# A change to a kernel

A Trainium2 kernel in Tile for eight cores. Each change is traced through the code before it is run; then its result is given, and at the end why.

## The inputs

From the reference program:

~~~python
kernel_name = 'mk_adj_preln_d4_adj_128_4bd874'
~~~

The reference program's inputs, by name, type and shape, before any split over the cores:

~~~text
x: bfloat16 [32, 512, 128]
adj: bfloat16 [512, 512]
L0_gnn_W: bfloat16 [2, 128, 128]
L0_gnn_e: bfloat16 [1, 256]
L0_gnn_bias: bfloat16 [128]
L1_gnn_Theta1: bfloat16 [640, 128]
L1_gnn_bias: bfloat16 [128]
L2_gnn_psi_w: bfloat16 [128, 128]
L2_gnn_psi_b: bfloat16 [128]
L2_gnn_phi1_w: bfloat16 [256, 128]
L2_gnn_phi1_b: bfloat16 [128]
L2_gnn_phi2_w: bfloat16 [128, 128]
L2_gnn_phi2_b: bfloat16 [128]
L3_gnn_q: bfloat16 [128, 128]
L3_gnn_k: bfloat16 [128, 128]
L3_gnn_v: bfloat16 [128, 128]
~~~

## The kernel

This version passes the check below.

~~~python
from contextlib import ExitStack
import concourse.bass as bass
import concourse.tile as tile
from concourse import mybir
from concourse.libnrt import PhysicalAddress, get_dma_mask_from_physical, logical_to_physical_core_id
BF = mybir.dt.bfloat16
F32 = mybir.dt.float32
I32 = mybir.dt.int32
ALU = mybir.AluOpType
ACT = mybir.ActivationFunctionType
AX = mybir.AxisListType
ENG = mybir.EngineType
NB = 4
NT = 4
P = 128
N = 512
EPS = 1e-5
BIG = float(2 ** 53)
ORDER = """
W2_0:-:A:- m0:-:V:- W2_1:-:V:- m1:-:V:- W2_3:-:A:- m2:-:V:- W2_2:-:A:- m3:-:V:- pc:0:P:1 em:-:V:- exc:-:V:-
pc:1:P:2 gva:-:G:- mq3:-:V:- mq2:-:A:- tot:-:P:3 mq1:-:V:- fill:18:P:4 th5:-:V:- hr:0:V:- mq0:-:A:- Wd:-:G:-
Hs1:-:G:- Hs4:-:V:- sq0:1:A:- Hs2:-:V:- pc:2:P:4 Hs3:-:V:- phwd:0:P:5 sq0:0:A:- Hs0:-:V:- phw1:0:P:6 rowc:-:V:-
pv0:1:P:7 RT2:-:G:- fill:3:P:0 sq0:2:A:- pv0:0:P:0 pc:3:P:3 RT0:-:V:- RT1:-:G:- lv0:1:A:- lv0:0:A:- hr:2:V:-
pv0:2:P:1 sq0:3:A:- ms0_0:-:P:7 ms1_0:-:P:0 rs0:1:G:- RT3:-:V:- hr:3:A:- ms0_1:-:P:- gvb:-:V:- ms0_2:-:P:-
lv0:2:V:- RTB:-:V:- hr:1:A:- psl:-:P:4 gvc:-:V:- ms0_3:-:P:- rs0:0:G:- pV0:-:P:1 tgt:-:V:- sc0:-:V:- bf:-:G:-
DW:-:G:- pV1:-:P:3 hwd:0:A:- mx0:-:V:- C0:-:V:- rs0:2:G:- phwd:2:P:2 Ee0:-:A:- pS0a:-:P:4 mx1:-:V:- pms:-:A:-
pS1a:-:P:5 hw1:0:V:- phwd:3:P:7 Ee1:-:A:- Tq:-:G:- ptr:-:P:1 ed:-:V:- hwd:2:A:- tot1:-:V:- phwd:1:P:6 tot2:-:V:-
pb:-:P:3 ms1_1:-:P:- rec:-:V:- hwd:1:V:- ms1_2:-:P:- eek:-:A:- ms1_3:-:P:- phi2c:-:G:- wk:-:V:- phw1:3:P:2
b2c:-:V:- sc1:-:V:- pS3a:-:P:6 Rw0:-:A:- phw1:1:P:3 Rw1:-:A:- pS0b:-:P:- pS3b:-:P:- hw1:1:A:- C1:-:V:-
pS1b:-:P:- pS2a:-:P:1 pS2b:-:P:- pS0c:-:P:- pS2c:-:P:- ST0:-:V:- pS1c:-:P:- ST2:-:A:- pS3c:-:P:- pv0:3:P:0
ST1:-:V:- phw1:2:P:3 Db0:-:G:- S0:1:P:4 ST3:-:V:- S0:0:P:1 Db2:-:G:- S1:0:P:- Db1:-:G:- S1:1:P:- lv0:3:V:-
hw1:2:V:- S2:1:P:- Db3:-:G:- S3:1:P:- rs0:3:G:- S2:0:P:- Sd:1:P:- S3:0:P:- xb:1:V:- S0:2:P:5 S1:2:P:- hwd:3:A:-
Sd:0:P:- hw1:3:V:- jm:1:P:- qkT0:-:P:6 S2:2:P:- xb:0:V:- sqa:1:A:- S0:3:P:0 S1:3:P:- qkT:-:V:- pva:1:P:3
hra:1:V:- jm:0:P:- lva:1:A:- S2:3:P:- sqa:0:A:- S3:3:P:- rsa:1:G:- Sd:3:P:- hra:0:A:- M0:-:P:2 S3:2:P:- xb:3:V:-
Sd:2:P:- pva:0:P:7 pba:1:P:6 M:-:V:- jm:3:P:- lva:0:V:- ha:1:V:- fill:7:P:3 rsa:0:G:- sqa:3:A:- xb:2:V:-
pz:1:P:3 pq0:1:P:2 z:1:A:- hra:3:V:- pva:3:P:7 pba:0:P:6 jm:2:P:- lva:3:V:- ha:0:V:- pq1:1:P:- hra:2:A:-
rsa:3:G:- sqa:2:A:- pr0:1:P:3 q:1:V:- pz:0:P:7 pba:3:P:6 z:0:V:- pva:2:P:2 pr1:1:P:- lva:2:V:- ha:3:V:-
rsa:2:G:- pq0:0:P:7 r1:1:A:- pq1:0:P:- open:-:G:- xr:1:G:- pba:2:P:2 q:0:A:- pr0:0:P:6 ha:2:V:- cen:1:P:-
pz:3:P:3 sqb:1:A:- pr1:0:P:- z:3:A:- hrb:1:V:- pvb:1:P:7 pq0:3:P:2 r1:0:V:- lvb:1:A:- pq1:3:P:- rsb:1:G:-
cen:0:P:- q:3:A:- xr:0:G:- pz:2:P:3 pr0:3:P:7 hrb:0:A:- z:2:V:- pq0:2:P:6 pbb:1:P:2 sqb:0:A:- pr1:3:P:- hb:1:V:-
pvb:0:P:3 pf:1:P:2 r1:3:A:- lvb:0:V:- pq1:2:P:- f:1:V:- rsb:0:G:- py:1:P:3 xr:3:G:- q:2:V:- ps0:1:P:7 y:1:A:-
pr0:2:P:2 cen:3:P:- pbb:0:P:6 sqb:3:A:- ps1:1:P:- hb:0:V:- hrb:3:A:- pf:0:P:3 r2:1:A:- pvb:3:P:6 pr1:2:P:-
lvb:3:V:- f:0:A:- rsb:3:G:- phi2:1:P:- r1:2:V:- py:0:P:6 sqc:1:A:- px:1:P:7 y:0:A:- cen:2:P:- xr:2:G:- xt:1:V:-
pbb:3:P:3 hrc:1:A:- pvc:1:P:2 ps0:0:P:6 lvc:1:V:- hb:3:V:- ps1:0:P:- sqb:2:A:- rsc:1:G:- hrb:2:V:- pf:3:P:7
r2:0:A:- pvb:2:P:2 pbc:1:P:4 lvb:2:V:- fill:3:P:3 f:3:A:- hc:1:V:- rsb:2:G:- px:0:P:3 phi2:0:P:- xt:0:V:-
pg:1:P:2 sqc:0:A:- py:3:P:6 ps0:3:P:7 g:1:V:- hrc:0:A:- pbb:2:P:4 pvc:0:P:3 y:3:V:- sc00:1:P:2 lvc:0:A:-
sc01:1:P:1 rsc:0:G:- hb:2:V:- th00:1:A:- sc10:1:P:3 ps1:3:P:- th01:1:A:- th10:1:A:- pf:2:P:6 ex0:1:A:- r2:3:V:-
pbc:0:P:2 pu:1:P:4 sc11:1:P:1 hc:0:V:- f:2:A:- phi2:3:P:- mu0:1:G:- px:3:P:3 hv:1:V:- sqc:3:A:- py:2:P:7
xt:3:V:- pg:0:P:2 th11:1:A:- pvc:3:P:6 pu:0:P:4 g:0:A:- lvc:3:V:- y:2:V:- ps0:2:P:1 ex1:1:A:- sc11:0:P:3
hrc:3:V:- rsc:3:G:- sc10:0:P:6 U0:1:P:2 hv:0:V:- th10:0:A:- sc01:0:P:7 mu1:1:G:- th11:0:A:- ot0:1:V:- sc00:0:P:0
pbc:3:P:6 th01:0:A:- ps1:2:P:- hc:3:V:- th00:0:A:- ex1:0:A:- pu:3:P:4 r2:2:V:- pg:3:P:3 U1:1:P:2 ex0:0:A:-
g:3:V:- mu1:0:G:- phi2:2:P:- px:2:P:7 ot1:1:V:- send:1:G:- sqc:2:A:- sc10:3:P:6 xt:2:V:- sc11:3:P:0 hrc:2:A:-
pvc:2:P:1 sc00:3:P:3 mu0:0:V:- th10:3:A:- sc01:3:P:2 fill:1:P:7 lvc:2:A:- U1:0:P:7 hv:3:V:- th01:3:A:- rsc:2:G:-
U0:0:P:5 th00:3:A:- ot1:0:V:- fill:7:P:6 th11:3:A:- ot0:0:V:- send:0:G:- ex0:3:A:- pbc:2:P:6 fill:14:P:1
hc:2:V:- ex1:3:A:- mu0:3:V:- pg:2:P:1 pu:2:P:2 g:2:A:- U0:3:P:4 mu1:3:V:- hv:2:A:- sc00:2:P:3 ot0:3:V:-
sc10:2:P:7 th00:2:A:- U1:3:P:0 th10:2:A:- sc11:2:P:5 ot1:3:V:- send:3:G:- sc01:2:P:6 th11:2:A:- fill:41:P:1
th01:2:A:- ex1:2:A:- ex0:2:A:- mu1:2:V:- U1:2:P:1 mu0:2:V:- fill:4:P:2 ot1:2:V:- sendh1:2:G:- U0:2:P:2 ot0:2:V:-
sendh0:2:G:-
""".split()
def input_shard_spec():
    return {"x": (("core_a", "core_b", "hbm"), None, None)}
def kernel(tc, ins, outs):
    nc = tc.nc
    out = outs[0]
    groups = [list(range(8))]
    PE, V, S, G = nc.tensor, nc.vector, nc.scalar, nc.gpsimd
    def mm(o, l, r, start=False, stop=True):
        return PE.matmul(o, l, r, start=start, stop=stop, skip_group_check=True)
    with (
        tc.tile_pool(name="const", bufs=1) as cp,
        tc.tile_pool(name="banks", bufs=1, space=bass.MemoryType.PSUM) as pp,
    ):
        def ct(shape, dt, name):
            return cp.tile(shape, dt, name=name)
        nc.scalar.preload_act_table_set("exp_and_others")
        adj = ct([P, NT, N], BF, "adj")
        adj_src = ins["adj"][:, :].rearrange("(p t) j -> p t j", t=NT)
        xT = ct([P, NB, N], BF, "xT")
        adjT = ct([P, NT, N], BF, "adjT")
        e_row, e_col = ct([1, 256], BF, "e_row"), ct([P, 2], BF, "e_col")
        W, Th = ct([P, 2, P], BF, "W"), ct([P, 5, P], BF, "Th")
        nc.sync.dma_start(out=adj[:, 0:2, :], in_=adj_src[:, 0:2, :])
        nc.scalar.dma_start(out=adj[:, 2:4, :], in_=adj_src[:, 2:4, :])
        nc.scalar.dma_start(out=e_row[:], in_=ins["L0_gnn_e"][:, :])
        nc.scalar.dma_start(out=e_col[:], in_=ins["L0_gnn_e"][0, :].rearrange("(k p) -> p k", p=P))
        for b in range(NB):
            nc.sync.dma_start_transpose(out=xT[:, b:b + 1, :], in_=ins["x"][b, :, :])
            if b == 1:
                nc.sync.dma_start(out=W[:], in_=ins["L0_gnn_W"][:, :, :].rearrange("k f g -> f k g"))
        vecs = ct([P, 5], BF, "vecs")
        for i, n in enumerate(("L1_gnn_bias", "L2_gnn_psi_b", "L2_gnn_phi1_b", "L2_gnn_phi2_b", "L0_gnn_bias")):
            nc.sync.dma_start(out=vecs[:, i:i + 1], in_=ins[n][:].unsqueeze(1))
        psi = ct([P, P], BF, "psi")
        nc.sync.dma_start(out=psi[:], in_=ins["L2_gnn_psi_w"][:, :])
        phi2 = ct([P, P], BF, "phi2")
        nc.sync.dma_start(out=phi2[:], in_=ins["L2_gnn_phi2_w"][:, :])
        phi1 = ct([P, 2, P], BF, "phi1")
        nc.sync.dma_start(out=phi1[:], in_=ins["L2_gnn_phi1_w"][:, :].rearrange("(k f) g -> f k g", f=P))
        nc.sync.dma_start(out=Th[:], in_=ins["L1_gnn_Theta1"][:, :].rearrange("(m f) g -> f m g", f=P))
        qkv = ct([P, 3, P], BF, "qkv")
        for i, n in enumerate(("L3_gnn_q", "L3_gnn_k", "L3_gnn_v")):
            nc.sync.dma_start(out=qkv[:, i, :], in_=ins[n][:, :])
        b2b = ct([P, P], BF, "b2b")
        nc.sync.dma_start(out=b2b[:], in_=ins["L2_gnn_phi2_b"][:].unsqueeze(0).to_broadcast([P, P]))
        def halves(t):
            return t[:].rearrange("p a n -> p (a n)").rearrange("p (i t n) -> p i t n", i=2, t=NT)
        for t in range(NT):
            nc.sync.dma_start_transpose(out=halves(adjT)[:, t // 2, :, (t % 2) * P:(t % 2 + 1) * P],
                                        in_=ins["adj"][t::NT, :])
        onesb = ct([P, N], BF, "onesb")
        V.memset(onesb[:], 1.0)
        onesf = ct([P, P], F32, "onesf")
        V.memset(onesf[:], 1.0)
        iok_i = ct([P, 256], I32, "iok_i")
        G.iota(iok_i[:], pattern=[[1, 256]], base=0, channel_multiplier=0)
        tri = ct([P, P], F32, "tri")
        G.affine_select(out=tri[:], in_=onesf[:], compare_op=ALU.is_gt, fill=0.0, base=0,
                        pattern=[[1, P]], channel_multiplier=-1)
        ident = ct([P, P], BF, "ident")
        G.affine_select(out=ident[:], in_=onesb[:, :P], compare_op=ALU.is_equal, fill=0.0, base=0,
                        pattern=[[-1, P]], channel_multiplier=1)
        iok = ct([P, 256], BF, "iok")
        G.tensor_copy(iok[:], iok_i[:])
        jm = ct([P, P], BF, "jm")
        V.memset(jm[:], -1.0 / P)
        jp = ct([P, P], BF, "jp")
        V.memset(jp[:], 1.0 / P)
        cen = ct([P, P], BF, "cen")
        G.tensor_tensor(out=cen[:], in0=ident[:], in1=jm[:], op=ALU.add)
        iop_i = ct([P, 2], I32, "iop_i")
        G.iota(iop_i[:], pattern=[[P, 2]], base=1, channel_multiplier=1)
        iop = ct([P, 2], F32, "iop")
        G.tensor_copy(iop[:], iop_i[:])
        capc = ct([P, 2], F32, "capc")
        G.memset(capc[:], 1.0e6)
        G.affine_select(out=capc[:, 1:2], in_=capc[:, 1:2], compare_op=ALU.not_equal, fill=-1.0, base=-(P - 1),
                        pattern=[[0, 1]], channel_multiplier=1)
        bigr = ct([1, P], BF, "bigr")
        V.memset(bigr[:], -BIG)
        epst = ct([P, 1], F32, "epst")
        V.memset(epst[:], EPS)
        mhalf = ct([P, NT], F32, "mhalf")
        V.memset(mhalf[:], -0.5)
        exc = ct([P, 5], F32, "exc")
        V.memset(exc[:, 0:1], 0.0)
        hv = [ct([P, NT, P + 1], BF, f"hv{b}") for b in range(NB)]
        for b in range(NB):
            G.memset(hv[b][:, :, P:P + 1], 1.0)
        warm = pp.tile([P, N], F32, name="k0")
        for i in range(8):
            mm(warm[:], onesb[:, 0:P], onesb[:], start=True)
        def bt(shape, dt, name):
            return [ct(shape, dt, f"{name}{b}") for b in range(NB)]
        R = {}
        h_, sq, lv, rs0 = bt([P, N], BF, "h"), bt([P, N], BF, "sq"), bt([P, NT], F32, "lv"), bt([P, NT], F32, "rs0")
        rs_ = bt([P, NT], BF, "rs")
        qf, zz = bt([P, NT, P], BF, "qf"), bt([P, NT, P], BF, "zz")
        hw1, hwd = bt([P, NT, P], BF, "hw1"), bt([P, NT, P], BF, "hwd")
        xb, r1, xr, r2 = (bt([P, N], BF, n) for n in ("xb", "r1", "xr", "r2"))
        xt, th, ex, ot = bt([P, NT, P], F32, "xt"), bt([P, NT, N], F32, "th"), bt([P, NT, N], BF, "ex"), bt([P, NT, P], BF, "ot")
        every = bt([P, 7, NT * P], BF, "every")
        rin, hr = bt([P, NT], F32, "rin"), bt([P, N], BF, "hr")
        mq, m = ex[0], ex[1]
        RT, RTB = (ex[2][:, 2 * i:2 * i + 2, :].rearrange("p a (c k) -> p (a c) k", k=256) for i in range(2))
        C, Rw = (ex[3][:, 2 * i:2 * i + 2, :] for i in range(2))
        sc = [th[0][:, 2 + i, :] for i in range(2)]
        Ee = th[1][:, 2, :].rearrange("p (k c) -> p k c", k=2)
        Hs = th[2][:, 2:4, :].rearrange("p a c -> p (a c)").bitcast(BF)[:, 0:1280].rearrange("p (t k) -> p t k", t=5)
        W2, ST = (ct([P, NT, N], BF, n) for n in ("W2", "ST"))
        Db, DW = (ct([P, NT, P], BF, n) for n in ("Db", "DW"))
        cnt, rc_, em, val = (ct([P, NT], F32, n) for n in ("cnt", "rc_", "em", "val"))
        th5, xs, rowc = ct([P, 5], F32, "th5"), ct([P, NT], F32, "xs"), ct([P, NT, 3], BF, "rowc")
        tgt, ext, cap, nmx, ed, sm, eek, tot, wk = (
            ct([P, 2], F32, n) for n in ("tgt", "ext", "cap", "nmx", "ed", "sm", "eek", "tot", "wk"))
        Wd, phi2c, M = (ct([P, P], BF, n) for n in ("Wd", "phi2c", "M"))
        b2c, pm = (ct([P, 1], F32, n) for n in ("b2c", "pm"))
        scr = ct([P, P], F32, "scr")
        Tq, t24 = ct([P, 3, P], BF, "Tq"), ct([P, P], F32, "t24")
        bf = ct([P, 5], F32, "bf")
        qkT = ct([P, 2 * P], BF, "qkT")
        B = {}
        def flat(t):
            return t[:].rearrange("p t f -> p (t f)")
        def bank(o, b, k, name=None):
            B[name or o, b] = pp.tile([P, N], F32, name=f"k{k}")
            return B[name or o, b]
        def evac(e, out, in_, bias=None, relu=False):
            if e is S:
                if bias is None:
                    S.activation(out, in_, ACT.Relu if relu else ACT.Copy)
                else:
                    S.activation(out, in_, ACT.Relu if relu else ACT.Identity, bias=bias)
            elif relu:
                if bias is None:
                    V.tensor_scalar(out=out, in0=in_, scalar1=0.0, scalar2=None, op0=ALU.max)
                else:
                    V.tensor_scalar(out=out, in0=in_, scalar1=bias, scalar2=0.0, op0=ALU.add, op1=ALU.max)
            elif bias is not None:
                V.tensor_scalar(out=out, in0=in_, scalar1=bias, scalar2=None, op0=ALU.add)
            else:
                V.tensor_copy(out, in_)
        def tok(o, lhs, w, start=True):
            for t in range(NT):
                mm(o[:, t * P:(t + 1) * P], lhs[:, t::NT], w, start=(start and t == 0))
        steps = {}
        def step(*names):
            def reg(f):
                for i, n in enumerate(names):
                    steps[n] = (f, i)
                return f
            return reg
        @step("m0", "m1", "m2", "m3")
        def _(e, b, k, t):
            e.tensor_scalar(out=m[:, t, :], in0=adj[:, t, :], scalar1=0.0, scalar2=0.0,
                            op0=ALU.is_gt, op1=ALU.add, accum_out=cnt[:, t:t + 1])
        @step("exc")
        def _(e, b, k, i):
            e.tensor_tensor_scan(out=exc[:, 1:5], data0=onesf[:, 0:NT], data1=cnt[:], initial=0.0,
                                 op0=ALU.mult, op1=ALU.add)
        @step("tot")
        def _(e, b, k, i):
            mm(bank("pst", b, k)[:, 0:5], tri[:], exc[:, 4:5].to_broadcast([P, 5]), start=True)
        @step("th5")
        def _(e, b, k, i):
            e.tensor_tensor(out=th5[:], in0=B["pst", b][:, 0:5], in1=exc[:], op=ALU.add)
        @step("Hs0", "Hs1", "Hs2", "Hs3", "Hs4")
        def _(e, b, k, t):
            if t < NT:
                e.tensor_scalar(out=Hs[:, t, :], in0=iok[:], scalar1=th5[:, t:t + 1], scalar2=None, op0=ALU.is_ge)
            else:
                e.tensor_scalar(out=Hs[:, t, :], in0=iok[:], scalar1=th5[:, t:t + 1], scalar2=-1.0,
                                op0=ALU.is_ge, op1=ALU.mult)
        @step("RT0", "RT1", "RT2", "RT3")
        def _(e, b, k, t):
            e.tensor_tensor(out=RT[:, t, :], in0=Hs[:, t, :], in1=Hs[:, t + 1, :],
                            op=ALU.subtract if t < NT - 1 else ALU.add)
        @step(*[f"ms{kt}_{t}" for kt in range(2) for t in range(NT)])
        def _(e, b, k, i):
            kt, t = divmod(i, NT)
            if t == 0:
                bank(f"ms{kt}", b, k)
            mm(B[f"ms{kt}", b][:], RT[:, t, kt * P:(kt + 1) * P], m[:, t, :], start=(t == 0), stop=(t == NT - 1))
        @step("RTB")
        def _(e, b, k, i):
            if e is S:
                S.activation(RTB, RT, ACT.Copy, scale=BIG)
            else:
                e.tensor_scalar(out=RTB, in0=RT, scalar1=BIG, scalar2=None, op0=ALU.mult)
        @step("rowc")
        def _(e, b, k, i):
            e.tensor_scalar(out=rowc[:, :, 0], in0=th5[:, 0:NT], scalar1=255.0, scalar2=None, op0=ALU.min)
            e.tensor_scalar(out=xs[:], in0=th5[:, 1:5], scalar1=-256.0, scalar2=0.0, op0=ALU.add, op1=ALU.max)
            e.tensor_scalar(out=rowc[:, :, 1], in0=xs[:], scalar1=256.0, scalar2=None, op0=ALU.min)
            e.tensor_scalar(out=xs[:], in0=xs[:], scalar1=-256.0, scalar2=0.0, op0=ALU.add, op1=ALU.max)
            e.tensor_scalar(out=rowc[:, :, 2], in0=xs[:], scalar1=256.0, scalar2=None, op0=ALU.min)
        @step("psl")
        def _(e, b, k, i):
            o = bank("psl", b, k)
            for kt in range(2):
                for t in range(NT):
                    mm(o[:, kt * 4:kt * 4 + 3], RT[:, t, kt * P:(kt + 1) * P], rowc[:, t, :],
                       start=(kt == 0 and t == 0), stop=(kt == 1 and t == NT - 1))
        @step("tgt")
        def _(e, b, k, i):
            o = B["psl", b][:, 0:8].rearrange("p (k c) -> p k c", c=4)
            e.tensor_tensor(out=tgt[:], in0=iop[:], in1=o[:, :, 0], op=ALU.subtract)
            e.tensor_reduce(out=ext[:], in_=o[:, :, 1:3], axis=AX.X, op=ALU.add)
            e.tensor_tensor(out=cap[:], in0=tgt[:], in1=capc[:], op=ALU.add)
        @step("pV0", "pV1")
        def _(e, b, k, kt):
            o = bank(f"pV{kt}", b, k)[:, 0:256]
            for t in range(NT):
                mm(o, RT[:, t, kt * P:(kt + 1) * P], RTB[:, t, :], start=(t == 0), stop=False)
            mm(o, onesb[0:1, 0:P], bigr[:, 0:1].to_broadcast([1, 256]), stop=False)
            mm(o, onesb[0:1, 0:P], e_row[:])
        @step("mx0", "mx1")
        def _(e, b, k, kt):
            e.tensor_reduce(out=nmx[:, kt:kt + 1], in_=B[f"pV{kt}", b][:, 0:256], axis=AX.X, op=ALU.max, negate=True)
        @step("Ee0", "Ee1")
        def _(e, b, k, kt):
            e.activation(Ee[:, kt, :], B[f"pV{kt}", b][:, 0:256], ACT.Exp, bias=nmx[:, kt:kt + 1],
                         accum_out=sm[:, kt:kt + 1])
        @step("ed")
        def _(e, b, k, i):
            e.tensor_tensor(out=ed[:], in0=e_col[:], in1=nmx[:], op=ALU.add)
            e.tensor_scalar(out=ed[:], in0=ed[:], scalar1=0.0, scalar2=None, op0=ALU.min)
        @step("eek")
        def _(e, b, k, i):
            e.activation(eek[:], ed[:], ACT.Exp)
        @step("sc0", "sc1")
        def _(e, b, k, kt):
            c = cap[:, 1:2] if kt else capc[:, 0:1]
            e.tensor_tensor_scan(out=sc[kt], data0=c.to_broadcast([P, N]), data1=B[f"ms{kt}", b][:],
                                 initial=0.0, op0=ALU.min, op1=ALU.add)
        @step("C0", "C1")
        def _(e, b, k, kt):
            e.scalar_tensor_tensor(out=C[:, kt, :], in0=sc[kt], scalar=tgt[:, kt:kt + 1], in1=B[f"ms{kt}", b][:],
                                   op0=ALU.is_equal, op1=ALU.mult)
        @step("tot1")
        def _(e, b, k, i):
            e.tensor_tensor(out=tot[:], in0=ext[:], in1=Ee[:, :, 255], op=ALU.mult)
        @step("tot2")
        def _(e, b, k, i):
            e.tensor_tensor(out=tot[:], in0=tot[:], in1=sm[:], op=ALU.add)
        @step("rec")
        def _(e, b, k, i):
            e.reciprocal(wk[:], tot[:])
        @step("wk")
        def _(e, b, k, i):
            e.tensor_tensor(out=wk[:], in0=wk[:], in1=eek[:], op=ALU.mult)
        @step("ptr")
        def _(e, b, k, i):
            o = bank("ptr", b, k)[:].bitcast(BF)
            for kt in range(2):
                for t in range(NT):
                    PE.transpose(o[:, kt * N + t * P:kt * N + (t + 1) * P], RT[:, t, kt * P:(kt + 1) * P], ident[:])
        @step("Rw0", "Rw1")
        def _(e, b, k, kt):
            src = B["ptr", b][:].bitcast(BF)[:, kt * N:(kt + 1) * N]
            if e is S:
                S.activation(Rw[:, kt, :], src, ACT.Copy, scale=wk[:, kt:kt + 1])
            else:
                V.tensor_scalar(out=Rw[:, kt, :], in0=src, scalar1=wk[:, kt:kt + 1], scalar2=None, op0=ALU.mult)
        @step("gva")
        def _(e, b, k, i):
            e.tensor_scalar(out=rc_[:], in0=cnt[:], scalar1=1.0, scalar2=None, op0=ALU.max)
        @step("gvb")
        def _(e, b, k, i):
            e.reciprocal(rc_[:], rc_[:])
        @step("gvc")
        def _(e, b, k, i):
            e.scalar_tensor_tensor(out=val[:], in0=th5[:, 0:NT], scalar=256.0, in1=rc_[:], op0=ALU.is_ge, op1=ALU.mult)
            e.scalar_tensor_tensor(out=val[:], in0=cnt[:], scalar=0.0, in1=val[:], op0=ALU.is_equal, op1=ALU.max)
        @step("em")
        def _(e, b, k, i):
            e.tensor_scalar(out=em[:], in0=cnt[:], scalar1=0.0, scalar2=1.0 / N, op0=ALU.is_equal, op1=ALU.mult)
        @step("DW")
        def _(e, b, k, i):
            e.tensor_tensor(out=DW[:], in0=ident[:].unsqueeze(1).to_broadcast([P, NT, P]),
                            in1=val[:].unsqueeze(2).to_broadcast([P, NT, P]), op=ALU.mult)
        @step("mq0", "mq1", "mq2", "mq3")
        def _(e, b, k, t):
            if e is S:
                S.activation(mq[:, t, :], m[:, t, :], ACT.Identity, bias=em[:, t:t + 1])
            else:
                e.tensor_scalar(out=mq[:, t, :], in0=m[:, t, :], scalar1=em[:, t:t + 1], scalar2=None, op0=ALU.add)
        @step("pS0a", "pS1a", "pS2a", "pS3a")
        def _(e, b, k, j):
            o = bank(f"pS{j}", b, k)
            for t in range(NT):
                mm(o[:, t * P:(t + 1) * P], mq[:, t, j::NT], DW[:, t, :], start=(t == 0), stop=False)
        @step(*[f"pS{j}{c}" for c in "bc" for j in range(NT)])
        def _(e, b, k, i):
            kt, j = divmod(i, NT)
            mm(B[f"pS{j}", b][:], C[:, kt, j::NT], Rw[:, kt, :], stop=(kt == 1))
        @step("ST0", "ST1", "ST2", "ST3")
        def _(e, b, k, j):
            evac(e, ST[:, j, :], B[f"pS{j}", b][:])
        @step("Db0", "Db1", "Db2", "Db3")
        def _(e, b, k, j):
            e.tensor_tensor(out=Db[:, j, :], in0=ST[:, j, j * P:(j + 1) * P], in1=ident[:], op=ALU.mult)
        @step("Wd")
        def _(e, b, k, i):
            e.tensor_tensor(out=Wd[:], in0=W[:, 0, :], in1=W[:, 1, :], op=ALU.subtract)
        @step("Tq")
        def _(e, b, k, i):
            e.tensor_tensor(out=t24[:], in0=Th[:, 2, :], in1=Th[:, 4, :], op=ALU.add)
            e.tensor_tensor(out=Tq[:, 0, :], in0=t24[:], in1=t24[:], op=ALU.add)
            e.tensor_tensor(out=Tq[:, 1, :], in0=Th[:, 1, :], in1=Th[:, 3, :], op=ALU.add)
            e.tensor_tensor(out=Tq[:, 2, :], in0=Th[:, 0, :], in1=t24[:], op=ALU.subtract)
        @step("bf")
        def _(e, b, k, i):
            e.tensor_copy(bf[:], vecs[:])
        @step("pb")
        def _(e, b, k, i):
            mm(bank("pb", b, k)[:, 0:1], cen[:], vecs[:, 3:4], start=True)
        @step("b2c")
        def _(e, b, k, i):
            e.tensor_copy(b2c[:], B["pb", b][:, 0:1])
        @step("pms")
        def _(e, b, k, i):
            e.activation(scr[:], phi2[:], ACT.Copy, scale=1.0 / P, accum_out=pm[:])
        @step("phi2c")
        def _(e, b, k, i):
            e.tensor_scalar(out=phi2c[:], in0=phi2[:], scalar1=pm[:], scalar2=None, op0=ALU.subtract)
        @step("W2_0", "W2_1", "W2_2", "W2_3")
        def _(e, b, k, t):
            if e is S:
                S.activation(W2[:, t, :], adj[:, t, :], ACT.Square)
            else:
                e.tensor_tensor(out=W2[:, t, :], in0=adj[:, t, :], in1=adj[:, t, :], op=ALU.mult)
        @step("qkT0")
        def _(e, b, k, i):
            o = bank("qk", b, k)[:].bitcast(BF)
            PE.transpose(o[:, 0:P], qkv[:, 0, :], ident[:])
            PE.transpose(o[:, P:2 * P], qkv[:, 1, :], ident[:])
        @step("qkT")
        def _(e, b, k, i):
            evac(e, qkT[:], B["qk", b][:].bitcast(BF)[:, 0:2 * P])
        @step("M0")
        def _(e, b, k, i):
            mm(bank("M0", b, k)[:, 0:P], qkT[:, 0:P], qkT[:, P:2 * P], start=True)
        @step("M")
        def _(e, b, k, i):
            evac(e, M[:], B["M0", b][:, 0:P])
        @step("pc")
        def _(e, b, k, i):
            mm(bank("pc", b, k)[:], cen[:], xT[:, b, :], start=True)
        @step("sq0")
        def _(e, b, k, i):
            e.activation(sq[b][:], B["pc", b][:], ACT.Square)
        @step("hr")
        def _(e, b, k, i):
            evac(e, h_[b][:], B["pc", b][:], relu=True)
        @step("pv0", "pva", "pvb", "pvc")
        def _(e, b, k, i):
            o = bank(f"pv{'0abc'[i]}", b, k)
            for t in range(NT):
                mm(o[:, t:t + 1], sq[b][:, t::NT], jp[:, 0:1], start=(t == 0))
        @step("lv0", "lva", "lvb", "lvc")
        def _(e, b, k, i):
            src = B[f"pv{'0abc'[i]}", b][:, 0:NT]
            if e is S:
                S.activation(lv[b][:], src, ACT.Identity, bias=epst[:])
            else:
                V.tensor_scalar(out=lv[b][:], in0=src, scalar1=EPS, scalar2=None, op0=ALU.add)
        @step("rs0", "rsa", "rsb", "rsc")
        def _(e, b, k, i):
            e.tensor_tensor(out=(rs_[b] if i else rs0[b])[:], in0=lv[b][:], in1=mhalf[:], op=ALU.pow)
        @step("phw1", "phwd")
        def _(e, b, k, i):
            tok(bank(("phw1", "phwd")[i], b, k), h_[b], Wd[:] if i else W[:, 1, :])
        @step("hw1", "hwd")
        def _(e, b, k, i):
            src = B[("phw1", "phwd")[i], b]
            dst = (hw1, hwd)[i][b]
            if e is S:
                for t in range(NT):
                    S.activation(dst[:, t, :], src[:, t * P:(t + 1) * P], ACT.Copy, scale=rs0[b][:, t:t + 1])
            else:
                V.tensor_tensor(out=dst[:], in0=src[:].rearrange("p (t f) -> p t f", t=NT),
                                in1=rs0[b][:].unsqueeze(2).to_broadcast([P, NT, P]), op=ALU.mult)
        @step("S0", "S1", "S2", "S3")
        def _(e, b, k, j):
            if j == 0:
                R[b] = bank("R", b, k)
            mm(R[b][:].rearrange("f (p t) -> f t p", t=NT), hw1[b][:, j, :],
               ST[:, j, :].rearrange("j (t p) -> j t p", t=NT), start=(j == 0), stop=False)
        @step("Sd")
        def _(e, b, k, i):
            for t in range(NT):
                mm(R[b][:, t::NT], hwd[b][:, t, :], Db[:, t, :], stop=False)
        @step("xb")
        def _(e, b, k, i):
            e.scalar_tensor_tensor(out=xb[b][:], in0=R[b][:], scalar=bf[:, 4:5], in1=xT[:, b, :], op0=ALU.add, op1=ALU.add)
        @step("jm")
        def _(e, b, k, i):
            mm(R[b][:], cen[:], xb[b][:], start=True, stop=False)
        @step("sqa", "sqb", "sqc")
        def _(e, b, k, i):
            if i < 2:
                e.activation(sq[b][:], R[b][:], ACT.Square)
            else:
                e.activation(sq[b][:], R[b][:], ACT.Square, bias=b2c[:])
        @step("pba", "pbb", "pbc")
        def _(e, b, k, i):
            o = bank(f"pb{'abc'[i]}", b, k)
            for t in range(NT):
                mm(o[:, t::NT], rs_[b][:, t:t + 1].to_broadcast([P, P]), ident[:], start=(t == 0))
        @step("hra", "hrb", "hrc")
        def _(e, b, k, i):
            evac(e, hr[b][:], R[b][:], relu=True, bias=b2c[:] if i == 2 else None)
        @step("ha", "hb", "hc")
        def _(e, b, k, i):
            e.tensor_tensor(out=h_[b][:], in0=hr[b][:], in1=B[f"pb{'abc'[i]}", b][:], op=ALU.mult)
        @step("pz")
        def _(e, b, k, i):
            tok(bank("pz", b, k), h_[b], Tq[:, 0, :])
        @step("z")
        def _(e, b, k, i):
            evac(e, flat(zz[b]), B["pz", b][:])
        @step("pq0")
        def _(e, b, k, i):
            tok(bank("pq", b, k), h_[b], Tq[:, 1, :])
        @step("pq1")
        def _(e, b, k, i):
            for w in range(NT):
                for t in range(NT):
                    mm(B["pq", b][:, w * P:(w + 1) * P], adj[:, t, w::NT], zz[b][:, t, :])
        @step("q")
        def _(e, b, k, i):
            evac(e, flat(qf[b]), B["pq", b][:])
        @step("pr0")
        def _(e, b, k, i):
            mm(bank("pr", b, k)[:], Tq[:, 2, :], h_[b][:], start=True)
        @step("pr1")
        def _(e, b, k, i):
            for t in range(NT):
                mm(B["pr", b][:], qf[b][:, t, :], adj[:, t, :])
        @step("r1")
        def _(e, b, k, i):
            evac(e, r1[b][:], B["pr", b][:], bias=bf[:, 0:1], relu=True)
        @step("cen")
        def _(e, b, k, i):
            mm(R[b][:], cen[:], r1[b][:], stop=False)
        @step("xr")
        def _(e, b, k, i):
            e.tensor_tensor(out=xr[b][:], in0=xb[b][:], in1=r1[b][:], op=ALU.add)
        @step("pf")
        def _(e, b, k, i):
            mm(bank("pf", b, k)[:], psi[:], h_[b][:], start=True)
        @step("f")
        def _(e, b, k, i):
            evac(e, flat(qf[b]), B["pf", b][:], bias=bf[:, 1:2], relu=True)
        @step("py")
        def _(e, b, k, i):
            tok(bank("py", b, k), flat(qf[b]), phi1[:, 0, :])
        @step("y")
        def _(e, b, k, i):
            evac(e, flat(zz[b]), B["py", b][:])
        @step("ps0")
        def _(e, b, k, i):
            mm(bank("ps", b, k)[:], phi1[:, 1, :], h_[b][:], start=True)
        @step("ps1")
        def _(e, b, k, i):
            for t in range(NT):
                mm(B["ps", b][:], zz[b][:, t, :], W2[:, t, :])
        @step("r2")
        def _(e, b, k, i):
            evac(e, r2[b][:], B["ps", b][:], bias=bf[:, 2:3], relu=True)
        @step("phi2")
        def _(e, b, k, i):
            mm(R[b][:], phi2c[:], r2[b][:])
        @step("pg")
        def _(e, b, k, i):
            mm(bank("pg", b, k)[:], M[:], h_[b][:], start=True)
        @step("g")
        def _(e, b, k, i):
            evac(e, flat(qf[b]), B["pg", b][:])
        @step("pu")
        def _(e, b, k, i):
            o = bank("pu", b, k)
            for t in range(NT):
                mm(o[:, t * P:(t + 1) * P], h_[b][:, t * P:(t + 1) * P], qkv[:, 2, :], start=(t == 0))
        @step("hv")
        def _(e, b, k, i):
            evac(e, hv[b][:, :, 0:P], B["pu", b][:].rearrange("p (t f) -> p t f", t=NT))
        @step("px")
        def _(e, b, k, i):
            px = bank("px", b, k)
            tok(px, xr[b], ident[:])
            tok(px, r2[b], phi2[:], start=False)
        @step("xt")
        def _(e, b, k, i):
            e.tensor_tensor(out=xt[b][:], in0=B["px", b][:].rearrange("p (t f) -> p t f", t=NT),
                            in1=b2b[:].unsqueeze(1).to_broadcast([P, NT, P]), op=ALU.add)
        @step("sc00", "sc01", "sc10", "sc11")
        def _(e, b, k, iu):
            i, u = divmod(iu, 2)
            o = bank(f"sc{i}{u}", b, k)
            g = flat(qf[b]).rearrange("f (p t) -> f t p", t=NT)[:, 2 * i:2 * i + 2, :]
            for t in range(2):
                mm(o[:, t * 256:(t + 1) * 256].rearrange("m (t p) -> m t p", t=2), h_[b][:, (2 * u + t) * P:(2 * u + t + 1) * P], g,
                   start=(t == 0))
        @step("th00", "th01", "th10", "th11")
        def _(e, b, k, iu):
            i, u = divmod(iu, 2)
            e.activation(halves(th[b])[:, i, 2 * u:2 * u + 2, :], B[f"sc{i}{u}", b][:].rearrange("m (t n) -> m t n", t=2),
                         ACT.Tanh, scale=1.0 / (8.0 * (P ** 0.5)))
        @step("ex0", "ex1")
        def _(e, b, k, i):
            e.activation(halves(ex[b])[:, i, :, :], halves(th[b])[:, i, :, :], ACT.Exp, scale=8.0)
        @step("mu0", "mu1")
        def _(e, b, k, i):
            e.tensor_tensor(out=halves(ex[b])[:, i, :, :], in0=halves(ex[b])[:, i, :, :], in1=halves(adjT)[:, i, :, :],
                            op=ALU.mult)
        @step("U0", "U1")
        def _(e, b, k, i):
            pu = bank(f"U{i}", b, k)
            for n2 in range(2):
                for t in range(NT):
                    mm(pu[:, n2 * 256:n2 * 256 + P + 1], halves(ex[b])[:, i, t, n2 * P:(n2 + 1) * P], hv[b][:, t, :],
                       start=(t == 0 and n2 == 0), stop=(t == NT - 1))
        @step("ot0", "ot1")
        def _(e, b, k, i):
            pu = B[f"U{i}", b]
            e.reciprocal(rin[b][:, 2 * i:2 * i + 2], pu[:].rearrange("p (n c) -> p n c", n=2)[:, :, P])
            for n2 in range(2):
                nt = i * 2 + n2
                e.scalar_tensor_tensor(out=ot[b][:, nt, :], in0=pu[:, n2 * 256:n2 * 256 + P],
                                       scalar=rin[b][:, nt:nt + 1], in1=xt[b][:, nt, :], op0=ALU.mult, op1=ALU.add)
        @step("sendh0", "sendh1", "send")
        def _(e, b, k, i):
            c = slice(0, NT) if i == 2 else slice(2 * i, 2 * i + 2)
            src = flat(ot[b]) if i == 2 else ot[b][:, c, :].rearrange("p t f -> p (t f)")
            w = slice(c.start * P, c.stop * P)
            sem = tcc.sems[len(sent)]
            arrivals = 0
            for r in range(1, 8):
                ps_, pd_ = (logical_to_physical_core_id(x, 0, trn_type="TRN2") for x in (r, 0))
                arrivals += bin(get_dma_mask_from_physical(ps_, pd_)).count("1")
            for arm in tc.SwitchCoreId([ENG.Pool, ENG.SP], n=256):
                me = arm.logical % 8
                root = PhysicalAddress.from_phys(
                    logical_to_physical_core_id(arm.logical - me, arm.node_id_4, trn_type="TRN2"))
                if me == 0:
                    if not sent:
                        tcc.wait_entry_barrier(synchronizes=[t[:] for t in every])
                    nc.sync.dma_start(out=out[b, :, :].rearrange("(p t) f -> p (t f)", t=NT)[:, w], in_=src)
                    tcc.wait_inc(sem, arrivals, acquire=[every[b][:, :, w]])
                    nc.sync.dma_start(
                        out=out.rearrange("(r b) (p t) f -> b p r (t f)", b=NB, t=NT)[b, :, 1:8, w],
                        in_=every[b][:, :, w])
                else:
                    tcc.remote_dma(every[b][:, me - 1, w], src, remote_sem=sem, pid=root.pnc,
                                   routing_id=root.rid,
                                   dma_engine_mask=get_dma_mask_from_physical(arm.pa.phys, root.phys))
            sent.append(b)
        sent = []
        engines = {"P": PE, "A": S, "V": V, "G": G}
        with ExitStack() as stack:
            stack.enter_context(tc.manual_schedule(engines={ENG.PE, ENG.Activation, ENG.DVE, ENG.Pool}))
            for entry in ORDER:
                name, b, e, k = entry.split(":")
                if name == "open":
                    tcc = stack.enter_context(
                        tc.collective(replica_groups=groups, shared_outs=[t[:] for t in every], sems=NB + 1))
                    continue
                if name == "fill":
                    w = pp.tile([P, N], F32, name=f"k{k}")
                    for c in range(0, int(b), N // P):
                        mm(w[:], onesb[:, 0:P], onesb[:], start=True) if int(b) - c >= N // P else mm(
                            w[:, 0:(int(b) - c) * P], onesb[:, 0:P], onesb[:, 0:(int(b) - c) * P], start=True)
                    continue
                b = None if b == "-" else int(b)
                f, i = steps[name]
                f(engines[e], b, None if k == "-" else int(k), i)
~~~

## The check

Each version is built for the chip and then run in the instruction-level simulator with its race detector on. The run must end, and the outputs must be finite and agree with the reference within bounds. A version can fail by a data race, a semaphore race, a deadlock, NaN or inf, wrong values, a read of memory that it has not written, or a refusal by the build. The simulator fills memory that was never written with NaN and refuses most reads of bytes that still belong to an earlier tile. Tile gives a tile its slot at its first write; tiles of one tag take their slots in the order in which the code first writes them, while other ready work may be reordered; a deadlock over slots is found when the kernel is built. The race detector takes semaphore waits and drains, with what follows from them, as order. Queue order serves between TensorE's matmuls and transposes, except in the row-tile case below; on another engine it does not order a compute instruction's write after an earlier compute instruction's read, whatever the distance. It also counts as data races, when nothing orders them, two engines on one PSUM bank and 32-partition quadrant, reads included; two matmuls from different row tiles of one tiling mode into one bank and quadrant; and two Pool instructions in which different Q7 cores both read or both write the same 16 partitions, the cores being counted from each operand's start partition. A wait on an engine's compute instruction covers its earlier compute instructions. Most reads of SBUF or PSUM bytes last written under another tensor's name are refused, padding included.

## Change 1, to the kernel above

~~~diff
--- before.py
+++ after.py
@@ -11,6 +11,7 @@
 AX = mybir.AxisListType
 ENG = mybir.EngineType
 NB = 4
+HALVED = 2
 NT = 4
 P = 128
 N = 512
@@ -157,8 +158,13 @@
         qf, zz = bt([P, NT, P], BF, "qf"), bt([P, NT, P], BF, "zz")
         hw1, hwd = bt([P, NT, P], BF, "hw1"), bt([P, NT, P], BF, "hwd")
         xb, r1, xr, r2 = (bt([P, N], BF, n) for n in ("xb", "r1", "xr", "r2"))
-        xt, th, ex, ot = bt([P, NT, P], F32, "xt"), bt([P, NT, N], F32, "th"), bt([P, NT, N], BF, "ex"), bt([P, NT, P], BF, "ot")
-        every = bt([P, 7, NT * P], BF, "every")
+        xt, th, ex = bt([P, NT, P], F32, "xt"), bt([P, NT, N], F32, "th"), bt([P, NT, N], BF, "ex")
+        sends = [x.split(":") for x in ORDER if x.startswith("send")]
+        pieces = {}
+        for x in sends:
+            pieces[int(x[1])] = [slice(0, 2), slice(2, NT)] if len(pieces) >= NB - HALVED else [slice(0, NT)]
+        every = {(b, c.start): ct([P, 7, (c.stop - c.start) * P], BF, f"every{b}_{c.start}") for b in pieces for c in pieces[b]}
+        ot = {(b, c.start): ct([P, c.stop - c.start, P], BF, f"ot{b}_{c.start}") for b in pieces for c in pieces[b]}
         rin, hr = bt([P, NT], F32, "rin"), bt([P, N], BF, "hr")
         mq, m = ex[0], ex[1]
         RT, RTB = (ex[2][:, 2 * i:2 * i + 2, :].rearrange("p a (c k) -> p (a c) k", k=256) for i in range(2))
@@ -169,7 +175,7 @@
         W2, ST = (ct([P, NT, N], BF, n) for n in ("W2", "ST"))
         Db, DW = (ct([P, NT, P], BF, n) for n in ("Db", "DW"))
         cnt, rc_, em, val = (ct([P, NT], F32, n) for n in ("cnt", "rc_", "em", "val"))
-        th5, xs, rowc = ct([P, 5], F32, "th5"), ct([P, NT], F32, "xs"), ct([P, NT, 3], BF, "rowc")
+        th5, xs, xs2, rowc = ct([P, 5], F32, "th5"), ct([P, NT], F32, "xs"), ct([P, NT], F32, "xs2"), ct([P, NT, 3], BF, "rowc")
         tgt, ext, cap, nmx, ed, sm, eek, tot, wk = (
             ct([P, 2], F32, n) for n in ("tgt", "ext", "cap", "nmx", "ed", "sm", "eek", "tot", "wk"))
         Wd, phi2c, M = (ct([P, P], BF, n) for n in ("Wd", "phi2c", "M"))
@@ -248,11 +254,11 @@
                 e.tensor_scalar(out=RTB, in0=RT, scalar1=BIG, scalar2=None, op0=ALU.mult)
         @step("rowc")
         def _(e, b, k, i):
+            e.tensor_scalar(out=xs[:], in0=th5[:, 1:5], scalar1=-256.0, scalar2=0.0, op0=ALU.add, op1=ALU.max)
+            e.tensor_scalar(out=xs2[:], in0=th5[:, 1:5], scalar1=-512.0, scalar2=0.0, op0=ALU.add, op1=ALU.max)
             e.tensor_scalar(out=rowc[:, :, 0], in0=th5[:, 0:NT], scalar1=255.0, scalar2=None, op0=ALU.min)
-            e.tensor_scalar(out=xs[:], in0=th5[:, 1:5], scalar1=-256.0, scalar2=0.0, op0=ALU.add, op1=ALU.max)
             e.tensor_scalar(out=rowc[:, :, 1], in0=xs[:], scalar1=256.0, scalar2=None, op0=ALU.min)
-            e.tensor_scalar(out=xs[:], in0=xs[:], scalar1=-256.0, scalar2=0.0, op0=ALU.add, op1=ALU.max)
-            e.tensor_scalar(out=rowc[:, :, 2], in0=xs[:], scalar1=256.0, scalar2=None, op0=ALU.min)
+            e.tensor_scalar(out=rowc[:, :, 2], in0=xs2[:], scalar1=256.0, scalar2=None, op0=ALU.min)
         @step("psl")
         def _(e, b, k, i):
             o = bank("psl", b, k)
@@ -581,41 +587,47 @@
                 for t in range(NT):
                     mm(pu[:, n2 * 256:n2 * 256 + P + 1], halves(ex[b])[:, i, t, n2 * P:(n2 + 1) * P], hv[b][:, t, :],
                        start=(t == 0 and n2 == 0), stop=(t == NT - 1))
+        def ot_tile(b, nt):
+            c = [c for c in pieces[b] if c.start <= nt < c.stop][0]
+            return ot[b, c.start][:, nt - c.start, :]
         @step("ot0", "ot1")
         def _(e, b, k, i):
             pu = B[f"U{i}", b]
             e.reciprocal(rin[b][:, 2 * i:2 * i + 2], pu[:].rearrange("p (n c) -> p n c", n=2)[:, :, P])
             for n2 in range(2):
                 nt = i * 2 + n2
-                e.scalar_tensor_tensor(out=ot[b][:, nt, :], in0=pu[:, n2 * 256:n2 * 256 + P],
+                e.scalar_tensor_tensor(out=ot_tile(b, nt), in0=pu[:, n2 * 256:n2 * 256 + P],
                                        scalar=rin[b][:, nt:nt + 1], in1=xt[b][:, nt, :], op0=ALU.mult, op1=ALU.add)
-        @step("sendh0", "sendh1", "send")
-        def _(e, b, k, i):
-            c = slice(0, NT) if i == 2 else slice(2 * i, 2 * i + 2)
-            src = flat(ot[b]) if i == 2 else ot[b][:, c, :].rearrange("p t f -> p (t f)")
-            w = slice(c.start * P, c.stop * P)
-            sem = tcc.sems[len(sent)]
+        @step("send", "sendh1")
+        def _(e, b, k, i):
+            first = not sent
             arrivals = 0
             for r in range(1, 8):
                 ps_, pd_ = (logical_to_physical_core_id(x, 0, trn_type="TRN2") for x in (r, 0))
                 arrivals += bin(get_dma_mask_from_physical(ps_, pd_)).count("1")
+            sems = [tcc.sems[len(sent) + j] for j in range(len(pieces[b]))]
+            sent.extend(sems)
             for arm in tc.SwitchCoreId([ENG.Pool, ENG.SP], n=256):
                 me = arm.logical % 8
                 root = PhysicalAddress.from_phys(
                     logical_to_physical_core_id(arm.logical - me, arm.node_id_4, trn_type="TRN2"))
                 if me == 0:
-                    if not sent:
-                        tcc.wait_entry_barrier(synchronizes=[t[:] for t in every])
-                    nc.sync.dma_start(out=out[b, :, :].rearrange("(p t) f -> p (t f)", t=NT)[:, w], in_=src)
-                    tcc.wait_inc(sem, arrivals, acquire=[every[b][:, :, w]])
-                    nc.sync.dma_start(
-                        out=out.rearrange("(r b) (p t) f -> b p r (t f)", b=NB, t=NT)[b, :, 1:8, w],
-                        in_=every[b][:, :, w])
+                    if first:
+                        tcc.wait_entry_barrier(synchronizes=[t[:] for t in every.values()])
+                    for c in pieces[b]:
+                        nc.sync.dma_start(out=out[b, :, :].rearrange("(p t) f -> p (t f)", t=NT)[:, c.start * P:c.stop * P],
+                                          in_=flat(ot[b, c.start]))
+                    for c, sem in zip(pieces[b], sems):
+                        got = every[b, c.start][:]
+                        tcc.wait_inc(sem, arrivals, acquire=[got])
+                        nc.sync.dma_start(
+                            out=out.rearrange("(r b) (p t) f -> b p r (t f)", b=NB, t=NT)[b, :, 1:8, c.start * P:c.stop * P],
+                            in_=got)
                 else:
-                    tcc.remote_dma(every[b][:, me - 1, w], src, remote_sem=sem, pid=root.pnc,
-                                   routing_id=root.rid,
-                                   dma_engine_mask=get_dma_mask_from_physical(arm.pa.phys, root.phys))
-            sent.append(b)
+                    for c, sem in zip(pieces[b], sems):
+                        tcc.remote_dma(every[b, c.start][:, me - 1, :], flat(ot[b, c.start]), remote_sem=sem, pid=root.pnc,
+                                       routing_id=root.rid,
+                                       dma_engine_mask=get_dma_mask_from_physical(arm.pa.phys, root.phys))
         sent = []
         engines = {"P": PE, "A": S, "V": V, "G": G}
         with ExitStack() as stack:
@@ -624,7 +636,9 @@
                 name, b, e, k = entry.split(":")
                 if name == "open":
                     tcc = stack.enter_context(
-                        tc.collective(replica_groups=groups, shared_outs=[t[:] for t in every], sems=NB + 1))
+                        tc.collective(replica_groups=groups, shared_outs=[t[:] for t in every.values()], sems=len(every)))
+                    continue
+                if name == "sendh0":
                     continue
                 if name == "fill":
                     w = pp.tile([P, N], F32, name=f"k{k}")
~~~

### Trace

1. The hunks in order.
 - Hunk 1 adds `HALVED = 2`.
 - Hunk 2 drops the per-batch `every` and `ot` lists and builds `sends`, `pieces`, and the dicts `every[(b, start)]` and `ot[(b, start)]` in pool `const` (bufs=1, a distinct name each).
 - Hunk 3 adds `xs2`, `[P, 4]` F32.
 - Hunk 4 reorders `rowc` and takes column 2 from `xs2`.
 - Hunk 5 adds `ot_tile`, and registers the send step as `"send", "sendh1"`. It loops over pieces, with one semaphore per piece.
 - Hunk 6 opens the collective with `sems=len(every)` and skips `sendh0`. `ORDER` is not in the diff.

2. `pieces` by hand. The entries of `ORDER` that start with `send` are, in order, `send:1`, `send:0`, `send:3`, `sendh1:2`, `sendh0:2`.
 - The test is `len(pieces) >= NB - HALVED`, that is 2, and the right side is evaluated before the key is stored.
 - Batch 1 sees length 0 and gets `[0:4]`. Batch 0 sees 1 and gets `[0:4]`. Batch 3 sees 2 and gets `[0:2],[2:4]`.
 - Batch 2 sees 3 and gets the two halves; its second entry sees 4 and stores the same list again.
 - The keys are therefore (1,0), (0,0), (3,0), (3,2), (2,0), (2,2), six in all, with no key lost.

3. Space. A whole `every` is 7·512·2 = 7168 bytes per partition, and each half is 7·256·2 = 3584. Batch totals are unchanged. `ot` is 1024 bytes whole, or 512 + 512. Only `xs2` is added, 16 bytes before padding. Growth is negligible, so no sum is needed.

4. `rowc`. Does `xs2` hold the old second value? The old form was max(max(t−256, 0)−256, 0). For t = 100 it gives 0 and the new max(t−512, 0) gives 0. For t = 400 the old form gives max(144−256, 0) = 0, and the new one 0. For t = 700 both give 188. The values agree.
 - `xs2` is written by the second instruction of the step and read by the fifth, both VectorE. The dependence is through tiles, so the read-after-write wait comes from Tile. All operands are SBUF F32 with a BF output, as before. Nothing is wrong here.

5. Semaphores. Are there enough, and does each core index the same one? `sems = [tcc.sems[len(sent) + j] ...]` is computed before the arm loop, and `sent.extend(sems)` follows.
 - `send:1` takes index 0 and `sent` becomes length 1. `send:0` takes 1. `send:3` takes 2 and 3. `sendh1:2` takes 4 and 5.
 - Six are allocated by `sems=len(every)`, so the last index is 5. Sender and root use the same list, and each semaphore has one wait for `arrivals`.
 - `first = not sent` is taken before the extension, so the root's explicit `tcc.wait_entry_barrier` is called only in `send:1`, over all six `every` tiles. The indices hold.

6. Shapes of one remote transfer. For (3,2), `every[3, 2][:, me - 1, :]` is `[P, 256]`, and `flat(ot[3, 2])` is `[P, 2·128]`. On the root, `got` is `[P, 7, 256]` and the `out` view is cut to columns 256:512, which is `[P, 7, 256]`. For me = 7 the row is 6, inside 7. These agree.

7. `ot_tile`. `ot1:3` has i = 1, so nt = 2 and 3. The piece `[2:4]` matches, giving indices 0 and 1 of `ot[3, 2]`. `ot0:1` has nt = 0 and 1 in piece `[0:4]`, indices 0 and 1. The indices are right, and the VectorE operands (PSUM, an SBUF pointer scalar, SBUF) are the same kinds as before.

8. When is each `ot` piece written relative to the send that reads it?
 - Batch 1: `ot0:1` comes, then `ot1:1`, then `send:1`. Both halves are written first.
 - Batch 0: `ot1:0`, then `ot0:0`, with `send:0` next in the listing after `ot0:0`. Good.
 - Batch 3: `ot0:3`, `ot1:3`, `send:3`. Good, so both (3,0) and (3,2) are written.

9. Batch 2 is different. The tail of `ORDER` reads `ot1:2:V:- sendh1:2:G:- U0:2:P:2 ot0:2:V:- sendh0:2:G:-`.
 - At `ot1:2`, i = 1, nt = 2 and 3, so only `ot[2, 2]` is written. At `sendh1:2` the new step runs `for c in pieces[b]`, which is both `0:2` and `2:4`.
 - On the root it issues `nc.sync.dma_start(... in_=flat(ot[b, c.start]))` with c.start = 0, reading `ot[2, 0]`. On the other cores `tcc.remote_dma(..., flat(ot[b, c.start]), ...)` reads it too.
 - The old code at this entry had i = 1 and `c = slice(2, 4)`, so it read only columns just written.

10. Does anything write `ot[2, 0]` before that point? Its only writer is `ot_tile(b, nt)` with b = 2 and nt = 0 or 1, which occurs only in `ot0:2`. That entry comes after `sendh1:2`. It is a tile of its own, under its own name `ot2_0` in `const`, so no earlier store reaches it, and no memset touches it.
 - Could the wait be supplied by dependency tracking? Dependencies follow the order in which the code issues accesses. The read comes first in the trace, so the later `ot0:2` write becomes a write-after-read. It waits for the send, and the send waits for no write.
 - Could the skipped entry repair it? `if name == "sendh0": continue` issues nothing, so the data of `ot0:2` is never sent.

11. What is met first? `ot[2, 0]` gets its slot at its first write, and here an access reads it before any write. It is either refused as a read of an unwritten tile, or the DMA reads bytes never written, which hold NaN. Those would then be carried to `out` in columns 0:256 of batch 2. A data race on the tile is not the primary finding, because the write is ordered after the read. No cycle appears: `ot0:2` needs `U0:2`, which needs no send.

12. Weighing. Space, semaphore count, shapes and `rowc` close. The certain fault, on every schedule and every core, is that `sendh1:2` reads `ot[2, 0]` one entry before its only writer. The forecast is a failure as a read of memory that was never written. NaN in the output is the next likeliest label for the same fault, and a build complaint about the tile without a slot comes after that.

Verdict before the run: it reads memory that it has not written, or goes out of bounds (chance of passing: 3 in 100).

### Result

The version read memory that it had not written, or went out of bounds.

~~~text
concourse.bass_interp.WorkerFailure: Worker process crashed during simulation: 2 (exit code 1), 3 (exit code 1), 4 (exit code 1), 5 (exit code 1), 8 (exit code 1)
Worker 2 raised RuntimeError: Attempt to read data for sbuf tensor ot2_0_266 (id: 113) accessed memory that's uninitialized
(The other workers' errors are in this exception's `raised`, and on stderr.)
~~~

## Trying a fix

Steps 9 to 11 found it. The tensor `ot2_0_266` in worker 2's message is `ot[2, 0]`, read at `sendh1:2` before `ot0:2` writes it. The joint send must run at `sendh0:2`, the later entry, so the registered name and the skipped name change places.

~~~diff
--- before.py
+++ after.py
@@ -599,5 +599,5 @@
                 e.scalar_tensor_tensor(out=ot_tile(b, nt), in0=pu[:, n2 * 256:n2 * 256 + P],
                                        scalar=rin[b][:, nt:nt + 1], in1=xt[b][:, nt, :], op0=ALU.mult, op1=ALU.add)
-        @step("send", "sendh1")
+        @step("send", "sendh0")
         def _(e, b, k, i):
             first = not sent
@@ -639,5 +639,5 @@
                         tc.collective(replica_groups=groups, shared_outs=[t[:] for t in every.values()], sems=len(every)))
                     continue
-                if name == "sendh0":
+                if name == "sendh1":
                     continue
                 if name == "fill":
~~~

At `sendh0:2` both `ot1:2` and `ot0:2` stand earlier, so both pieces are written and Tile orders the sends after them. The four sends still use semaphore indices 0 to 5 of six, and space is unchanged. The crash may have hidden a fault in the two-piece send, but batch 3 already has that form with both pieces written. Disjoint tiles and columns make a race there unlikely, so a pass is expected. Chance of passing: 91 in 100.

The patched version passed the check.

The run confirms that issuing the joint send at `sendh0:2`, after both halves are written, ends the uninitialized read; the patched version was not run on a chip. The patch cures the fault and keeps the split and the per-piece semaphores. It gives up the place of the `2:4` send before `U0:2` and `ot0:2`. The order could instead be mended in `ORDER`, by moving `sendh1:2` behind `ot0:2`.

## Why change 1 failed

The rule that decides is the check's own: no byte may be read by a DMA or a `remote_dma` before it is written. Tile can make a later write wait for an earlier read, but never an earlier read wait for a later write. Before the change `sendh1` took only the slice `2:4`, and `sendh0` sent the rest after its writer.

A chip would be harmed too, as the code shows: the bytes sent for that half are not the result, and the right ones are never sent.

The trace in hindsight. Steps 9 and 10 decided it. Two details of the trace are false, and neither changes the verdict. Step 12 puts the read "one entry before its only writer", but `U0:2` stands between them, so `ot0:2` is two entries after `sendh1:2`. Step 4's "BF output" holds only for the three `rowc` writes, since `xs` and `xs2` are F32. The first result settles the doubt left in steps 11 and 12 between a refused read, NaN carried to `out` and a build complaint: the simulator ran and refused the read. Step 12's "every core" follows from the code, but the message lists workers 2, 3, 4, 5 and 8 only. The failing run did not complete the check, so its outputs were not compared with the reference. The patched version keeps the semaphore count, the shapes and `xs2`, and passed with the race detector on, which agrees with steps 4 to 6.

To carry over. When separate half-sends are merged into one call that loops over all pieces, check at each remaining schedule entry that every piece it reads has its writer earlier in the list, and that what a skipped entry used to send is sent at an entry that stands after its writer.
